# Hyperbolic relational message passing with GRU and graph convolution layers

A Trainium2 kernel in raw Bass, and a series of changes to it. Each change is traced through the code, then its result is given.

Edges are first bucketed by 128-node block with histogram matmuls, and their payload tiles are written to DRAM for eight later passes over 52 groups of 32 tiles. In the first two passes the tensor engine transposes one-hot matrices (`turn`), fetches head and relation rows with them (`fetch`), and later scatters the finished messages (`sum_group`), while the scalar engine empties the PSUM banks of `turn` and `fetch` in `steps` and answers function requests from the vector engine. The other passes gather rows by indirect DMA and scatter them in the same way; between passes, the blocks go, seven at a time, through GRU or convolution stages. Explicit semaphores order the handoffs between engines, two PSUM banks alternate per role in the passes, and `meet` is a barrier of all five engines.

## The inputs

The reference program's inputs, by name, type and shape:

~~~text
x: float32 [12500, 64]
src: int32 [200000]
dst: int32 [200000]
edge_type_33: int32 [200000]
edge_weight1: float32 [200000, 1]
L0_gnn_relation_emb: float32 [32, 64]
L1_gnn_msg_W: float32 [2, 64, 129]
L1_gnn_msg_b: float32 [2, 64]
L1_gnn_gru_Wih: float32 [2, 192, 64]
L1_gnn_gru_bih: float32 [2, 192]
L1_gnn_gru_Whh: float32 [2, 192, 64]
L1_gnn_gru_bhh: float32 [2, 192]
L2_gnn_W1_l: float32 [64, 16]
L2_gnn_b1: float32 [16]
L2_gnn_W1_r: float32 [64, 16]
L2_gnn_W2_l: float32 [16, 64]
L2_gnn_b2: float32 [64]
L2_gnn_W2_r: float32 [16, 64]
L3_gnn_W1_l: float32 [128, 64]
L3_gnn_b1: float32 [128]
L3_gnn_W1_r: float32 [128, 64]
L3_gnn_W2_l: float32 [64, 128]
L3_gnn_b2: float32 [64]
L3_gnn_W2_r: float32 [64, 128]
~~~

## The kernel

This version passes the check below. Parts that the changes do not touch are left out, as marked.

~~~python
import concourse.bass as bass
from concourse import mybir
from contextlib import ExitStack
FP32 = mybir.dt.float32
BF16 = mybir.dt.bfloat16
I32 = mybir.dt.int32
I16 = mybir.dt.int16
ALU = mybir.AluOpType
ACT = mybir.ActivationFunctionType
AX = mybir.AxisListType
P = 128
D = 64
N = 12500
NB = -(-N // P)
LAST = N - (NB - 1) * P
E = 200000
EP, EC = 125, E // 125
R = 32
G = 32
QG = G // 4
GROUPS = 52
TILES = GROUPS * G
assert TILES >= E // P + NB and GROUPS % 2 == 0
ITERS = GROUPS // 2
W = D + 2
TW = 100
C_EE, C_NE, C_A, C_PP = 96, 97, 98, 99
RW = D + 2
CH = 5
HC = 40
NCH = HC // CH
GITERS = EC // HC // 2
KB = 7
NITERS = NB // KB
assert NITERS * KB == NB
MIN_NORM = 1e-15
MAX_NORM = 1.0 - 0.004
ARTANH_MAX = 1.0 - 1e-7
LN_EPS = 1e-5
PASSES = 8
AHEAD = (2, 2)
SLOTS = 56
def build(nc, a, out):
    ctx = ExitStack()
    with ctx:
        def sb(name, shape, dt=FP32):
            return ctx.enter_context(nc.sbuf_tensor(name, shape, dt))
        def sem(name):
            return ctx.enter_context(nc.semaphore(name))
        payload = [nc.dram_tensor(f"payload_{k}", (TILES * P, 4), I32, kind="Internal").ap() for k in ("src", "dst")]
        block_rows = [nc.dram_tensor(f"block_rows_{k}", (2, TILES), I16, kind="Internal").ap() for k in ("src", "dst")]
        table_hyp = nc.dram_tensor("table_hyp", (NB * P, TW), FP32, kind="Internal").ap()
        table_lin = nc.dram_tensor("table_lin", (NB * P, D), FP32, kind="Internal").ap()
        xs = sb("xs", [P, NB, D])
        acc = sb("acc", [P, NB, W])
        tab = sb("tab", [P, NB, TW])
        rows = sb("rows", [P, 2, G, TW])
        onehot = sb("onehot", [P, 2, G, P])
        head0 = sb("head0", [P, G, TW])
        rel0 = sb("rel0", [P, G, RW])
        msg = sb("msg", [P, G, W])
        type_hot = sb("type_hot", [P, 2, G, R])
        sel_t = sb("sel_t", [P, 2, 4 * P])
        type_t = sb("type_t", [P, 2, P])
        pay = sb("pay", [P, 2, G, 4], I32)
        sc = sb("sc", [P, SLOTS, G])
# ... lines 67 to 75 left out
        relT = sb("relT", [D, R])
        relblk = sb("relblk", [P, 4, RW])
        flat_x = xs[:, :, :].rearrange("p b d -> p (b d)")
        head = [head0[:, :, :], flat_x[:, 0:G * TW].rearrange("p (t c) -> p t c", c=TW)]
        rel = [rel0[:, :, :], flat_x[:, G * TW:G * (TW + RW)].rearrange("p (t c) -> p t c", c=RW)]
        flat_rel = rel0[:, :, :].rearrange("p t c -> p (t c)")
        w_c1 = flat_rel[:, 0:2 * P].rearrange("p (l c) -> p l c", l=2)
        w_c2 = flat_rel[:, 2 * P:4 * P].rearrange("p (l c) -> p l c", l=2)
        w_cnt = flat_rel[0:D + 3, 6 * P:7 * P].rearrange("p (t c) -> p t c", t=2)
        b_c1 = flat_rel[:, 4 * P:4 * P + 2]
        b_c2 = flat_rel[:, 5 * P:6 * P].rearrange("p (l c) -> p l c", l=2)
        flat_head = head0[:, :, :].rearrange("p t c -> p (t c)")
        w_msg = flat_head[:, 0:2 * D].rearrange("p (t d) -> p t d", t=2)
        w_ih = flat_head[0:D + 1, 2 * D:8 * D].rearrange("p (t d) -> p t d", t=2)
        w_hh = flat_head[0:D + 1, 8 * D:14 * D].rearrange("p (t d) -> p t d", t=2)
        flat_rows = rows[:, :, :, :].rearrange("p a b c -> p (a b c)")
        big = flat_rows[:, 0:NB * D].rearrange("p (b d) -> p b d", d=D)
        y = tab[:, :, :].rearrange("p a b -> p (a b)")[:, 0:NB * D].rearrange("p (b d) -> p b d", d=D)
        flat_hot = onehot[:, :, :, :].rearrange("p a b c -> p (a b c)")
        hist = flat_hot.bitcast(BF16)[0:EP, 0:2 * HC * NB].rearrange("p (h c b) -> p h c b", h=2, b=NB)
        flat_tab = tab[:, :, :].rearrange("p a b -> p (a b)")
        edges_in = flat_tab.bitcast(I32)[0:EP, 0:4 * EC].rearrange("p (k c) -> p k c", k=4)
        stage = flat_rows.bitcast(I32)[0:EP, 0:2 * HC * 4].rearrange("p (h c k) -> p h c k", h=2, k=4)
        keyf = flat_rows.bitcast(BF16)[0:EP, 800:800 + EC]
        addr = flat_rows.bitcast(I32)[0:EP, 2100:2100 + 2 * HC].rearrange("p (h c) -> p h c", h=2)
        posf = flat_rows[0:EP, 2200:2200 + HC]
        posi = flat_rows.bitcast(I32)[0:EP, 2250:2250 + 4 * HC].rearrange("p (k c) -> p k c", k=4)
        picked = flat_rows[0:EP, 2500:2500 + CH * NB].rearrange("p (c b) -> p c b", b=NB)
        start_f = flat_rows[:, 3000:3000 + CH * NB].rearrange("p (c b) -> p c b", b=NB)
        count_f = flat_rows[:, 3500:3500 + CH * NB].rearrange("p (c b) -> p c b", b=NB)
        bucket = flat_rows[:, 4000:4000 + 6 * NB].rearrange("p (k b) -> p k b", b=NB)
        bucket_i = flat_rows.bitcast(I32)[:, 4600:4600 + 2 * NB].rearrange("p (k b) -> p k b", b=NB)
        TPP = TILES // P
        tile_no = flat_rows[:, 4800:4800 + TPP]
        tile_blk = flat_rows[:, 4820:4820 + TPP]
        tile_off = flat_rows.bitcast(I16)[:, 2 * 4840:2 * 4840 + 2 * TPP].rearrange("p (k t) -> p k t", k=2)
        tile_cmp = flat_rows[:, 4900:4900 + TPP * NB].rearrange("p (t b) -> p t b", b=NB)
        fill = msg[:, :, :].rearrange("p a b -> p (a b)").bitcast(I32)[:, 0:G * 4].rearrange("p (t k) -> p t k", k=4)
        hot = flat_hot
        def part(width, at=[0]):
            v = hot[:, at[0]:at[0] + KB * width].rearrange("p (b c) -> p b c", c=width)
            at[0] += KB * width
            return v
        st_us, st_xs = [part(P), part(P)], [part(D + 3), part(D + 3)]
        st_uT, st_xT, st_hT, st_g, st_o = part(P), part(P), part(P), part(256), part(D)
        st_u = st_us[0]
        bank = [ctx.enter_context(nc.psum_tensor(f"bank{i}", [P, 512], FP32)) for i in range(8)]
        ps_sel, ps_rel, ps_head, ps_sum = bank[0:2], bank[2:4], bank[4:6], bank[6:8]
        ps_type = [b[:, 3 * P:4 * P] for b in ps_sum]
        tick = {k: sem(f"tick_{k}") for k in ("sp", "pool", "dve", "act", "pe")}
        arrived = sem("arrived")
        loads = sem("loads")
        stores = sem("stores")
        cleared = sem("cleared")
        x_again = sem("x_again")
        S = {}
        for k in range(2):
            for n in ("hist_counted", "start_ready", "ranked", "rank_read", "staged", "hot_ready"):
                S[n, k] = sem(f"{n}_{k}")
            S["sent", k] = [sem(f"sent_{k}_{h}") for h in range(2)]
            for n in ("norms_asked", "norms_done", "q_staged", "q_transposed", "q_copied", "q_made", "q_kept"):
                S[n, k] = sem(f"{n}_{k}")
        for n in range(PASSES):
            S["loaded", n] = [sem(f"loaded_{n}_{h}") for h in range(2)]
# ... lines 140 to 142 left out
            if n < 2:
                for m in ("transposed", "sel_copied", "fetched", "fetch_copied", "asked", "answered", "coefficients", "mixed"):
                    S[m, n] = sem(f"{m}_{n}")
        for n in range(4):
            for m in ("blk_staged", "blk_transposed", "blk_copied", "blk_mid", "blk_mid_kept", "blk_made", "blk_act", "blk_act2", "blk_back"):
                S[m, n + 10] = sem(f"{m}_{n}")
        block = ctx.enter_context(nc.Block())
        EPB = 5
        def over(v, w):
            return v.unsqueeze(2).to_broadcast([v.shape[0], v.shape[1], w])
        def meet(eng, k):
            eng.drain().then_inc(arrived, 1)
            eng.wait_ge(arrived, EPB * k)
        def await_reg(eng, who, s, v):
            eng.wait_ge(s, v)
            eng.sem_inc(tick[who], 1)
        pv = [p.rearrange("(g q t) k -> g q t k", q=P, t=G) for p in payload]
        B_CONST, B_G = 1, [2, 3]
        b_next = 4
        BN = {}
# ... lines 163 to 167 left out
        def run(n):
            q = [next(slot) for _ in range(n)][0]
            return sc[:, q:q + n, :]
        NN, YY, Q4, RN, T1, T2, BB, CC, CN, NR, DN, RD = (run(n) for n in (2, 2, 4, 2, 2, 2, 2, 4, 2, 2, 2, 2))
        PA, PB, MS, EW, EO, SQ, RS = (run(n) for n in (2, 2, 2, 4, 4, 2, 2))
        OM, KC, XY, DD, DC, U1, U2, U3, A1, B1 = (run(1)[:, 0, :] for _ in range(10))
        @block.sync
        def _(sp):
# ... lines 176 to 206 left out
            def load_rowoff(k):
                nonlocal n
                sp.dma_start(rowoff[0:1, :, :].rearrange("p k t -> p (k t)"),
                             block_rows[k].rearrange("k t -> (k t)").unsqueeze(0)).then_inc(loads, 16)
                n += 1
                sp.wait_ge(loads, n * 16)
            def run_pass(m, k):
                with sp.Fori(0, ITERS) as i:
                    for h in range(2):
                        await_reg(sp, "sp", S["rows_free", m], 2 * i + (h + 1))
                        sp.dma_start(pay[:, h, :, :],
                                     pv[k][bass.ds(2 * i + h, 1)].rearrange("a q t k -> (a q) t k")).then_inc(S["loaded", m][h], 16)
                sp.wait_ge(S["loaded", m][1], ITERS * 16)
                sp.wait_ge(S["loaded", m][0], ITERS * 16)
                meet(sp, BN[f"pass{m}"])
            def store_table(dst, srcv):
                nonlocal stored
                sp.dma_start(dst.rearrange("(b p) c -> p b c", p=P), srcv).then_inc(stores, 16)
                stored += 16
                sp.wait_ge(stores, stored)
            load_rowoff(0)
            sp.wait_ge(S["q_kept", 0], NITERS)
            store_table(table_hyp, tab[:, :, :])
            meet(sp, BN["prep0"])
            run_pass(0, 0)
            sp.wait_ge(S["q_kept", 1], NITERS)
            store_table(table_hyp, tab[:, :, :])
            meet(sp, BN["hop0"])
# ... lines 235 to 258 left out
            run_pass(2, 0)
            sp.wait_ge(S["blk_back", 10], NITERS + 1)
            store_table(table_lin, y)
            meet(sp, BN["gru0"])
            run_pass(3, 0)
            sp.wait_ge(S["blk_back", 11], NITERS + 2)
            store_table(table_lin, xs[:, :, :])
            load_rowoff(1)
            meet(sp, BN["gru1"])
            for l in range(2):
                run_pass(4 + 2 * l, 1)
                sp.wait_ge(S["blk_back", 12 + l], NITERS)
                store_table(table_lin, big)
                meet(sp, BN[f"c{l}a"])
                run_pass(5 + 2 * l, 1)
                if l == 0:
                    sp.wait_ge(S["blk_back", 12], NITERS + 1)
                    store_table(table_lin, xs[:, :, :])
                    meet(sp, BN["c0b"])
                else:
                    sp.wait_ge(S["blk_back", 13], NITERS + 1)
                    sp.dma_start(out[0:(NB - 1) * P, :].rearrange("(b p) d -> p b d", p=P), xs[:, 0:NB - 1, :]).then_inc(stores, 16)
                    sp.dma_start(out[(NB - 1) * P:N, :], xs[0:LAST, NB - 1, :]).then_inc(stores, 16)
# ... lines 282 to 285 left out
        def _(pool):
# ... lines 287 to 301 left out
            def gather(m, i, h):
                table, width = (table_hyp, TW) if m < 2 else (table_lin, D)
                await_reg(pool, "pool", S["loaded", m][h], 16 * i + 16)
                await_reg(pool, "pool", S["rows_free", m], 2 * i + (h + 1))
                for t in range(G):
                    pool.indirect_dma_start(
                        out=rows[:, h, t, 0:width], out_offset=None, in_=table[:, :],
                        in_offset=bass.IndirectOffsetOnAxis(ap=pay[:, h, t, 0:1], axis=0)).then_inc(S["gathered", m][h], 16)
            def mix(m, g, h):
                hd, rl = head[h][:, :, 0:D], rel[h][:, :, 0:D]
                await_reg(pool, "pool", S["coefficients", m], g + 1)
                nc.gpsimd.tensor_tensor(rl, rl, over(EO[:, 3, :], D), ALU.mult).then_inc(S["mixed", m], 1)
                await_reg(pool, "pool", S["mixed", m], 2 * g + 1)
                await_reg(pool, "pool", S["rows_free", m], g + 3)
                nc.gpsimd.tensor_tensor(hd, hd, rl, ALU.add).then_inc(S["mixed", m], 1)
# ... lines 317 to 342 left out
            for l in range(2):
# ... lines 344 to 346 left out
                meet(pool, BN[f"c{l}b"])
        @block.tensor
        def _(pe):
            meet(pe, B_CONST)
            for k in range(2):
                totals = bank[0]
                def count(h, first):
                    for c in range(NCH):
                        last = nc.tensor.matmul(totals[:, 0:CH * NB], ones_bf[0:EP, :],
                                                hist[:, h, c * CH:c * CH + CH, :].rearrange("p c b -> p (c b)"),
                                                start=first and c == 0, stop=False, skip_group_check=True)
                    last.then_inc(S["hist_counted", k], 1)
                for h in range(2):
                    pe.wait_ge(S["hot_ready", k], h + 1)
                    count(h, h == 0)
                with pe.Fori(0, GITERS - 1) as i:
                    for h in range(2):
                        await_reg(pe, "pe", S["hot_ready", k], 2 * i + (h + 3))
                        count(h, False)
                place = bank[1]
                pe.wait_ge(S["start_ready", k], 1)
                nc.tensor.matmul(place[0:EP, 0:CH * NB], ident[:, 0:EP], start_f.rearrange("p c b -> p (c b)"),
                                 start=True, stop=False, skip_group_check=True)
                with pe.Fori(0, GITERS) as i:
                    for h in range(2):
                        await_reg(pe, "pe", S["hot_ready", k], 2 * i + (h + 1 + 2 * GITERS))
                        for c in range(NCH):
                            hot_c = hist[:, h, c * CH:c * CH + CH, :].rearrange("p c b -> p (c b)")
                            nc.tensor.matmul(place[0:EP, 0:CH * NB], before[0:EP, 0:EP], hot_c,
                                             start=False, stop=False, skip_group_check=True).then_inc(S["ranked", k], 1)
                            await_reg(pe, "pe", S["rank_read", k], (2 * i + h) * NCH + (c + 1))
                            nc.tensor.matmul(place[0:EP, 0:CH * NB], notbefore[0:EP, 0:EP], hot_c,
                                             start=False, stop=False, skip_group_check=True)
                meet(pe, B_G[k])
            meet(pe, BN["x"])
            def make_q(k):
                with pe.Fori(0, NITERS) as i:
                    await_reg(pe, "pe", S["q_staged", k], i + 1)
                    for j in range(KB):
                        last = nc.tensor.transpose(bank[j // 4][0:D, (j % 4) * P:(j % 4) * P + P], st_u[:, j, 0:D], ident[:, :])
                    last.then_inc(S["q_transposed", k], 1)
                    await_reg(pe, "pe", S["q_copied", k], i + 1)
                    for j in range(KB):
                        last = nc.tensor.matmul(bank[2][:, j * R:j * R + R], st_uT[0:D, j, :], relT[:, :], start=True, stop=True)
                    last.then_inc(S["q_made", k], 1)
            regs = [pe.alloc_register(f"head_block_{j}") for j in range(4)]
            def turn(m, g, h, q):
                for j in range(4):
                    nc.tensor.transpose(ps_sel[q % 2][:, j * P:j * P + P], onehot[:, h, 4 * q + j, :], ident[:, :])
                nc.tensor.transpose(ps_type[q % 2], type_hot[:, h, 4 * q:4 * q + 4, :].rearrange("p a b -> p (a b)"),
                                    ident[:, :]).then_inc(S["transposed", m], 1)
            def fetch(m, g, h, q):
                pe.load(regs, rowoff[0:1, 1, bass.ds(g * G + 4 * q, 4)])
                await_reg(pe, "pe", S["fetch_copied", m], g * QG + (q + 1))
                await_reg(pe, "pe", S["sel_copied", m], g * QG + (q + 1))
                for j in range(4):
                    b = pe.snap(regs[j], min_val=0, max_val=(NB - 1) * TW)
                    nc.tensor.matmul(ps_head[q % 2][:, j * TW:j * TW + TW], sel_t[:, q % 2, j * P:j * P + P],
                                     flat_tab[:, bass.ds(b, TW)], start=True, stop=True)
                nc.tensor.matmul(ps_rel[q % 2][:, 0:4 * RW], type_t[:, q % 2, :],
                                 relblk[:, :, :].rearrange("p a b -> p (a b)"),
                                 start=True, stop=True).then_inc(S["fetched", m], 1)
            def fetch_group(m, g, h):
                await_reg(pe, "pe", S["hot_made", m], g + 1)
                turn(m, g, h, 0)
                for q in range(1, QG):
                    turn(m, g, h, q)
                    fetch(m, g, h, q - 1)
                fetch(m, g, h, QG - 1)
            def sum_group(m, g, h):
                hyp = m < 2
                if hyp:
                    await_reg(pe, "pe", S["answered", m], 5 * g + 5)
                for q in range(QG):
                    await_reg(pe, "pe", S["accumulated", m], g * QG + (q + 1))
                    for j in range(4):
                        t = 4 * q + j
                        mv = head[h][:, t, 0:W] if hyp else rows[:, h, t, 0:W]
                        last = nc.tensor.matmul(ps_sum[q % 2][:, j * W:j * W + W], onehot[:, h, t, :], mv, start=True, stop=True)
                    last.then_inc(S["scattered", m], 1)
            def run_pass(m):
                if m < 2:
                    fetch_group(m, 0, 0)
                    with pe.Fori(0, ITERS - 1) as i:
                        fetch_group(m, 2 * i + 1, 1)
                        sum_group(m, 2 * i, 0)
# ... lines 433 to 437 left out
                else:
                    with pe.Fori(0, ITERS) as i:
                        for h in range(2):
                            await_reg(pe, "pe", S["hot_made", m], 2 * i + (h + 1))
# ... lines 442 to 444 left out
            def gru(t):
                s = 10 + t
                def turn_blocks(step, h):
                    await_reg(pe, "pe", S["blk_staged", s], step + 1)
                    for j in range(KB):
                        nc.tensor.transpose(bank[j // 4][:, (j % 4) * P:(j % 4) * P + P], st_us[h][:, j, :], ident[:, :])
                    for j in range(KB):
                        last = nc.tensor.transpose(bank[2 + j // 4][0:D + 3, (j % 4) * P:(j % 4) * P + P], st_xs[h][:, j, :], ident[:, :])
                    last.then_inc(S["blk_transposed", s], 1)
                def gates(step):
                    await_reg(pe, "pe", S["blk_copied", s], step + 1)
                    for j in range(KB):
                        o = bank[4 + j // 4][0:D, (j % 4) * P:(j % 4) * P + P]
                        nc.tensor.matmul(o, w_msg[:, t, :], st_uT[:, j, :], start=True, stop=False)
                        last = nc.tensor.matmul(o, w_cnt[:, t, :], st_xT[0:D + 3, j, :], start=False, stop=True)
                    last.then_inc(S["blk_mid", s], 1)
                    await_reg(pe, "pe", S["blk_mid_kept", s], step + 1)
                    for j in range(KB):
                        bk, o = bank[4 + j // 2], (j % 2) * 256
                        nc.tensor.matmul(bk[:, o:o + P], st_hT[0:D + 1, j, :], w_ih[:, t, 0:P], start=True, stop=False)
                        nc.tensor.matmul(bk[:, o:o + P], st_xT[0:D + 1, j, :], w_hh[:, t, 0:P], start=False, stop=True)
                        nc.tensor.matmul(bk[:, o + P:o + P + D], st_hT[0:D + 1, j, :], w_ih[:, t, P:3 * D], start=True, stop=True)
                        last = nc.tensor.matmul(bk[:, o + P + D:o + 256], st_xT[0:D + 1, j, :], w_hh[:, t, P:3 * D], start=True, stop=True)
                    last.then_inc(S["blk_made", s], 1)
                turn_blocks(0, 0)
                with pe.Fori(0, NITERS // 2 - 1) as i:
                    gates(2 * i)
                    turn_blocks(2 * i + 1, 1)
                    gates(2 * i + 1)
                    turn_blocks(2 * i + 2, 0)
                gates(NITERS - 2)
                turn_blocks(NITERS - 1, 1)
                gates(NITERS - 1)
            def conv(l):
                s = 12 + l
                with pe.Fori(0, NITERS) as i:
                    await_reg(pe, "pe", S["blk_staged", s], i + 1)
                    for j in range(KB):
                        last = nc.tensor.transpose(bank[j // 4][:, (j % 4) * P:(j % 4) * P + P], st_u[:, j, :], ident[:, :])
                    last.then_inc(S["blk_transposed", s], 1)
                    await_reg(pe, "pe", S["blk_copied", s], i + 1)
                    for j in range(KB):
                        last = nc.tensor.matmul(bank[2 + j // 4][:, (j % 4) * P:(j % 4) * P + P], w_c1[:, l, :], st_uT[:, j, :],
                                                start=True, stop=True)
                    last.then_inc(S["blk_mid", s], 1)
                    await_reg(pe, "pe", S["blk_mid_kept", s], i + 1)
                    for j in range(KB):
                        last = nc.tensor.matmul(bank[4 + j // 4][:, (j % 4) * P:(j % 4) * P + P], st_hT[:, j, :], w_c2[:, l, :],
                                                start=True, stop=True)
                    last.then_inc(S["blk_made", s], 1)
# ... lines 495 to 515 left out
        def _(act):
# ... lines 517 to 520 left out
            def norms(k):
                act.wait_ge(S["norms_asked", k], 1)
                if k == 0:
                    nc.scalar.activation(relblk[:, :, D + 1], relblk[:, :, D], ACT.Sqrt)
                nc.scalar.activation(stat[:, 1, :], stat[:, 0, :], ACT.Sqrt).then_inc(S["norms_done", k], 1)
                act.wait_ge(S["norms_asked", k], 2)
                nc.scalar.activation(stat[:, 2, :], stat[:, 1, :], ACT.Tanh).then_inc(S["norms_done", k], 1)
            def make_q(k):
                with act.Fori(0, NITERS) as i:
                    await_reg(act, "act", S["q_transposed", k], i + 1)
                    nc.scalar.copy(st_uT[0:D, 0:4, :], bank[0][0:D, :].rearrange("p (b c) -> p b c", c=P))
                    nc.scalar.copy(st_uT[0:D, 4:KB, :], bank[1][0:D, 0:(KB - 4) * P].rearrange("p (b c) -> p b c", c=P)
                                   ).then_inc(S["q_copied", k], 1)
            def run_pass(m):
                if m >= 2:
                    meet(act, BN[f"pass{m}"])
                    return
                act.sem_inc(S["fetch_copied", m], 2)
                def steps(g, h):
                    def copy_sel(q):
                        await_reg(act, "act", S["transposed", m], g * QG + (q + 1))
                        nc.scalar.copy(sel_t[:, q % 2, :], ps_sel[q % 2][:, :])
                        nc.scalar.copy(type_t[:, q % 2, :], ps_type[q % 2]).then_inc(S["sel_copied", m], 1)
                    def copy_fetch(q):
                        await_reg(act, "act", S["fetched", m], g * QG + (q + 1))
                        nc.scalar.copy(head[h][:, 4 * q:4 * q + 4, :].rearrange("p a b -> p (a b)"), ps_head[q % 2][:, 0:4 * TW])
                        nc.scalar.copy(rel[h][:, 4 * q:4 * q + 4, :].rearrange("p a b -> p (a b)"),
                                       ps_rel[q % 2][:, 0:4 * RW]).then_inc(S["fetch_copied", m], 1)
                    copy_sel(0)
                    for q in range(1, QG):
                        copy_sel(q)
                        copy_fetch(q - 1)
                        yield
                    copy_fetch(QG - 1)
                    yield
                def answer(g, h, n, o, iv, f):
                    await_reg(act, "act", S["asked", m], 4 * g + n)
                    nc.scalar.activation(o, iv, f).then_inc(S["answered", m], 1)
                def group(g, h, ahead):
                    answer(g, h, 1, T1, T1, ACT.Tanh)
                    for _ in range(AHEAD[0]):
                        next(ahead, None)
                    answer(g, h, 2, U1, U2, ACT.Sqrt)
                    for _ in range(AHEAD[1]):
                        next(ahead, None)
                    answer(g, h, 3, SQ, SQ, ACT.Sqrt)
# ... lines 567 to 571 left out
                for _ in steps(0, 0):
                    pass
                with act.Fori(0, ITERS - 1) as i:
                    group(2 * i, 0, steps(2 * i + 1, 1))
                    group(2 * i + 1, 1, steps(2 * i + 2, 0))
# ... lines 577 to 579 left out
            def root(k, c):
                act.wait_ge(S["norms_asked", k], c)
                nc.scalar.activation(stat[:, 1, :], stat[:, 0, :], ACT.Sqrt).then_inc(S["norms_done", k], 1)
# ... lines 583 to 595 left out
            def copy_turned(s, both):
                nc.scalar.copy(st_uT[:, 0:4, :], bank[0][:, :].rearrange("p (b c) -> p b c", c=P))
                last = nc.scalar.copy(st_uT[:, 4:KB, :], bank[1][:, 0:(KB - 4) * P].rearrange("p (b c) -> p b c", c=P))
                if both:
                    nc.scalar.copy(st_xT[0:D + 3, 0:4, :], bank[2][0:D + 3, :].rearrange("p (b c) -> p b c", c=P))
                    last = nc.scalar.copy(st_xT[0:D + 3, 4:KB, :], bank[3][0:D + 3, 0:(KB - 4) * P].rearrange("p (b c) -> p b c", c=P))
                last.then_inc(S["blk_copied", s], 1)
            def gru(t):
                s = 10 + t
                def turned(step):
                    await_reg(act, "act", S["blk_transposed", s], step + 1)
                    copy_turned(s, True)
                def gates(step, more):
                    await_reg(act, "act", S["blk_mid", s], step + 1)
                    nc.scalar.copy(st_hT[0:D, 0:4, :], bank[4][0:D, :].rearrange("p (b c) -> p b c", c=P))
                    nc.scalar.copy(st_hT[0:D, 4:KB, :], bank[5][0:D, 0:(KB - 4) * P].rearrange("p (b c) -> p b c", c=P)
                                   ).then_inc(S["blk_mid_kept", s], 1)
                    await_reg(act, "act", S["blk_made", s], step + 1)
                    await_reg(act, "act", S["blk_back", s], step + 1)
                    for b in range(4):
                        w = min(2, KB - 2 * b)
                        v = bank[4 + b][:, 0:w * 256].rearrange("p (b c) -> p b c", c=256)
                        nc.scalar.activation(st_g[:, 2 * b:2 * b + w, 0:P], v[:, :, 0:P], ACT.Sigmoid)
                        last = nc.scalar.copy(st_g[:, 2 * b:2 * b + w, P:256], v[:, :, P:256])
                    last.then_inc(S["blk_act", s], 1)
                    if more:
                        turned(step + 1)
                    await_reg(act, "act", S["blk_act2", s], step + 1)
                    nc.scalar.activation(st_o[:, :, :], st_g[:, :, P:P + D], ACT.Tanh).then_inc(S["blk_act", s], 1)
                turned(0)
                with act.Fori(0, NITERS // 2 - 1) as i:
                    gates(2 * i, True)
                    gates(2 * i + 1, True)
                gates(NITERS - 2, True)
                gates(NITERS - 1, False)
                if t == 1:
                    act.wait_ge(S["blk_act2", s], NITERS + 1)
                    nc.scalar.activation(stat[:, 1, :], stat[:, 0, :], ACT.Sqrt).then_inc(S["blk_act", s], 1)
            def conv(l):
                s = 12 + l
                with act.Fori(0, NITERS) as i:
                    await_reg(act, "act", S["blk_transposed", s], i + 1)
                    copy_turned(s, False)
                    await_reg(act, "act", S["blk_mid", s], i + 1)
                    nc.scalar.activation(st_hT[:, 0:4, :], bank[2][:, :].rearrange("p (b c) -> p b c", c=P), ACT.Relu, bias=b_c1[:, l:l + 1])
                    nc.scalar.activation(st_hT[:, 4:KB, :], bank[3][:, 0:(KB - 4) * P].rearrange("p (b c) -> p b c", c=P), ACT.Relu,
                                         bias=b_c1[:, l:l + 1]).then_inc(S["blk_mid_kept", s], 1)
            run_pass(2)
            gru(0)
# ... lines 645 to 657 left out
        def _(dve):
            V = nc.vector
            def tt(o, x, y_, op, last=True):
                r = V.tensor_tensor(o, x, y_, op)
                if last:
                    dve.drain()
                return r
            def ts(o, x, c1, op1, c2=None, op2=None):
                if op2 is None:
                    V.tensor_scalar(o, x, c1, None, op1)
                else:
                    V.tensor_scalar(o, x, c1, c2, op1, op2)
                dve.drain()
            def stt(o, x, c, y_, o1, o2):
                V.scalar_tensor_tensor(out=o, in0=x, scalar=c, in1=y_, op0=o1, op1=o2)
                dve.drain()
            def recip(o, x):
                V.reciprocal(o, x)
                dve.drain()
            def rsum(o, x):
                V.reduce_sum(o, x, axis=AX.X)
                dve.drain()
# ... lines 680 to 697 left out
            TY = keyf
# ... lines 699 to 707 left out
            def make_hist(h, c0):
                V.tensor_tensor(hist[:, h, :, :], over(keyf[:, bass.ds(c0, HC)], NB),
                                iota_bf[0:EP, :].unsqueeze(1).to_broadcast([EP, HC, NB]), ALU.is_equal)
# ... lines 711 to 783 left out
            def squares(v, o):
                tt(big, v, v, ALU.mult)
                rsum(o, big)
# ... lines 787 to 808 left out
            def ask(m):
                dve.drain().then_inc(S["asked", m], 1)
            def answered(m, g, n):
                await_reg(dve, "dve", S["answered", m], 5 * g + n)
            def both(v):
                return v.unsqueeze(1).to_broadcast([P, 2, G])
            def four(v):
                return v.unsqueeze(1).to_broadcast([P, 4, G])
            def messages(m, g, h, between, meanwhile):
# ... lines 818 to 821 left out
                MUL, ADD, SUB, MAX = ALU.mult, ALU.add, ALU.subtract, ALU.max
                SH, HY, RT = Q4[:, 0:2, :], Q4[:, 1:3, :], Q4[:, 2:4, :]
# ... lines 824 to 827 left out
                def ttl(o, x, y_, op):
                    TT(o, x, y_, op)
                    level()
# ... lines 831 to 977 left out
            def make_hot(m, i, h):
                await_reg(dve, "dve", S["loaded", m][h], 16 * i + 16)
                V.tensor_tensor(onehot[:, h, :, :], over(pay[:, h, :, 1], P),
                                iota[:, :].unsqueeze(1).to_broadcast([P, G, P]), ALU.is_equal)
                if m < 2:
                    V.tensor_tensor(type_hot[:, h, :, :], over(pay[:, h, :, 2], R),
                                    iota[:, 1:R + 1].unsqueeze(1).to_broadcast([P, G, R]), ALU.is_equal)
                dve.drain().then_inc(S["hot_made", m], 1)
            def add_sums(m, g):
                for q in range(QG):
                    if q % 4 == 0:
                        dve.load(regs, rowoff[0:1, 0, bass.ds(g * G + 4 * q, 16)])
                    await_reg(dve, "dve", S["scattered", m], g * QG + (q + 1))
                    for j in range(4):
                        b = dve.snap(regs[4 * (q % 4) + j], min_val=0, max_val=(NB - 1) * W)
                        V.tensor_tensor(flat_acc[:, bass.ds(b, W)], flat_acc[:, bass.ds(b, W)],
                                        ps_sum[q % 2][:, j * W:j * W + W], ALU.add)
                        if j < 3:
                            dve.drain()
                    dve.drain().then_inc(S["accumulated", m], 1)
            def hyp_group(m, i, h, between, meanwhile):
                await_reg(dve, "dve", S["gathered", m][h], (i + 1) * (G * 16))
                await_reg(dve, "dve", S["fetch_copied", m], (2 * i + h) * QG + (QG + 2))
                messages(m, 2 * i + h, h, between, meanwhile)
            def run_pass(m):
# ... lines 1003 to 1014 left out
                else:
                    with dve.Fori(0, ITERS) as i:
                        for h in range(2):
                            make_hot(m, i, h)
                            await_reg(dve, "dve", S["gathered", m][h], (i + 1) * (G * 16))
                            add_sums(m, 2 * i + h)
                            dve.sem_inc(S["rows_free", m], 1)
                meet(dve, BN[f"pass{m}"])
            def hop(k, n0):
                ts(stat[:, 2, :], acc[:, :, D], 1.0, ALU.max)
                recip(stat[:, 2, :], stat[:, 2, :])
                tt(acc[:, :, 0:D], acc[:, :, 0:D], over(stat[:, 2, :], D), ALU.mult)
                squares(acc[:, :, 0:D], stat[:, 0, :])
                dve.drain().then_inc(S["norms_asked", k], 1)
                dve.wait_ge(S["norms_done", k], n0)
                ts(stat[:, 1, :], stat[:, 1, :], 1e-12, ALU.max)
                recip(stat[:, 2, :], stat[:, 1, :])
                tt(acc[:, :, 0:D], acc[:, :, 0:D], over(stat[:, 2, :], D), ALU.mult)
            def layernorm(v, ask_s, done_s, done_n):
                rsum(stat[:, 2, :], v)
                ts(stat[:, 2, :], stat[:, 2, :], 1.0 / D, ALU.mult)
                tt(v, v, over(stat[:, 2, :], D), ALU.subtract)
                squares(v, stat[:, 0, :])
                ts(stat[:, 0, :], stat[:, 0, :], 1.0 / D, ALU.mult, LN_EPS, ALU.add)
                dve.drain().then_inc(ask_s, 1)
                dve.wait_ge(done_s, done_n)
                recip(stat[:, 1, :], stat[:, 1, :])
                tt(xs[:, :, :], v, over(stat[:, 1, :], D), ALU.mult)
# ... lines 1043 to 1051 left out
            run_pass(1)
            V.memset(xs[64:128, NB - 1, :], 0.0)
            V.memset(flat_rel[:, 0:7 * P], 0.0)
            dve.drain().then_inc(cleared, 1)
            hop(1, 3)
            dve.wait_ge(x_again, 28 * 16)
            stt(acc[:, :, 0:D], tab[:, :, 0:D], 0.5, acc[:, :, 0:D], ALU.mult, ALU.add)
            stt(acc[:, :, 0:D], xs[:, :, :], 1.25, acc[:, :, 0:D], ALU.mult, ALU.add)
            layernorm(acc[:, :, 0:D], S["norms_asked", 1], S["norms_done", 1], 4)
            V.memset(rows[:, :, :, D:W], 1.0)
            meet(dve, BN["hop1"])
            meet(dve, BN["tab2"])
            def gru(t):
                s = 10 + t
                xin = xs if t == 0 else y
                dve.sem_inc(S["blk_back", s], 1)
                V.memset(st_hT[D:D + 1, :, :], 1.0)
                for h in range(2):
                    V.memset(st_xs[h][:, :, D:D + 1], 1.0)
                dve.drain()
                def stage_blocks(step, h):
                    bl, st_x, st_n = bass.ds(step * KB, KB), st_xs[h], st_us[h]
                    V.tensor_copy(st_x[:, :, 0:D], xin[:, bl, :])
                    V.tensor_copy(st_x[:, :, D + 1:D + 3], degree[:, bl, :])
                    V.tensor_copy(st_n[:, :, 0:D], acc[:, bl, 0:D])
                    dve.drain()
                    V.tensor_tensor(st_n[:, :, D:P], st_x[:, :, 0:D], st_x[:, :, D + 1:D + 2].to_broadcast([P, KB, D]), ALU.mult)
                    dve.drain().then_inc(S["blk_staged", s], 1)
                def finish(step, h):
                    bl, st_x = bass.ds(step * KB, KB), st_xs[h]
                    await_reg(dve, "dve", S["blk_act", s], 2 * step + 1)
                    tt(st_g[:, :, P + D:256], st_g[:, :, P + D:256], st_g[:, :, 0:D], ALU.mult)
                    tt(st_g[:, :, P:P + D], st_g[:, :, P:P + D], st_g[:, :, P + D:256], ALU.add)
                    dve.drain().then_inc(S["blk_act2", s], 1)
                    await_reg(dve, "dve", S["blk_act", s], 2 * step + 2)
                    tt(st_x[:, :, 0:D], st_x[:, :, 0:D], st_g[:, :, D:P], ALU.mult)
                    ts(st_g[:, :, D:P], st_g[:, :, D:P], -1.0, ALU.mult, 1.0, ALU.add)
                    tt(st_o, st_o, st_g[:, :, D:P], ALU.mult)
                    V.tensor_tensor(y[:, bl, :], st_o, st_x[:, :, 0:D], ALU.add)
                    dve.drain().then_inc(S["blk_back", s], 1)
                stage_blocks(0, 0)
                with dve.Fori(0, NITERS // 2 - 1) as i:
                    stage_blocks(2 * i + 1, 1)
                    finish(2 * i, 0)
                    stage_blocks(2 * i + 2, 0)
                    finish(2 * i + 1, 1)
                stage_blocks(NITERS - 1, 1)
                finish(NITERS - 2, 0)
                finish(NITERS - 1, 1)
                if t == 1:
                    tt(y, y, xs[:, :, :], ALU.add)
                    layernorm(y, S["blk_act2", s], S["blk_act", s], 2 * NITERS + 1)
                    dve.drain().then_inc(S["blk_back", s], 1)
                V.memset(rows[:, :, :, D:W], 1.0)
            def conv_a(l):
# ... lines 1107 to 1109 left out
                tt(acc[:, :, 0:D], acc[:, :, 0:D], over(stat[:, 4, :], D), ALU.mult)
                with dve.Fori(0, NITERS) as i:
                    bl = bass.ds(i * KB, KB)
                    V.tensor_copy(st_u[:, :, 0:D], acc[:, bl, 0:D])
# ... lines 1114 to 1116 left out
                    for b, w in ((0, 4), (4, KB - 4)):
                        v = bank[4 + b // 4][:, 0:w * P].rearrange("p (b c) -> p b c", c=P)
                        V.tensor_copy(big[:, bass.ds(i * KB + b, w), :], v[:, :, 0:D])
                        V.tensor_copy(y[:, bass.ds(i * KB + b, w), :], v[:, :, D:P])
                    dve.drain().then_inc(S["blk_back", s], 1)
            def conv_b(l):
                s = 12 + l
                tt(acc[:, :, 0:D], acc[:, :, 0:D], over(stat[:, 4, :], D), ALU.mult)
                tt(y, y, acc[:, :, 0:D], ALU.add)
                tt(y, y, b_c2[:, l, :].unsqueeze(1).to_broadcast([P, NB, D]), ALU.add)
                tt(y, y, xs[:, :, :], ALU.add)
                layernorm(y, S["blk_act2", s], S["blk_act", s], 1)
                dve.drain().then_inc(S["blk_back", s], 1)
                V.memset(rows[:, :, :, D:W], 1.0)
            run_pass(2)
# ... lines 1132 to 1145 left out
def kernel(**inputs):
# ... lines 1147 to 1161 left out
    x["iota"] = _np.tile(_np.arange(P, dtype=_np.float32), (P, 1))
# ... lines 1163 to 1165 left out
    for name, v in x.items():
        v = _np.ascontiguousarray(v)
        arrays[f"in_{name}"] = v
        aps[name] = nc.dram_tensor(f"in_{name}", v.shape, _mybir.dt.from_np(v.dtype), kind="ExternalInput").ap()
    out = nc.dram_tensor("out_0", (N, D), _mybir.dt.float32, kind="ExternalOutput").ap()
# ... lines 1171 to 1174 left out
~~~

## The check

Each version is built for the chip and then run in the instruction-level simulator with its race detector on. The run must end, and the outputs must be finite and agree with the reference within bounds. A version can fail by a data race (a PSUM bank conflict among them), a semaphore race, a deadlock, NaN or inf, wrong values, a read of memory that it has not written, or a refusal by the build. The simulator fills memory that was never written with NaN and refuses most reads of bytes that still belong to an earlier tile.

## Change 1, to the kernel above

~~~diff
--- before.py
+++ after.py
@@ -38,7 +38,7 @@
 ARTANH_MAX = 1.0 - 1e-7
 LN_EPS = 1e-5
 PASSES = 8
-AHEAD = (2, 2)
+AHEAD = (2, 1)
 SLOTS = 56
 def build(nc, a, out):
     ctx = ExitStack()
@@ -121,7 +121,7 @@
         st_u = st_us[0]
         bank = [ctx.enter_context(nc.psum_tensor(f"bank{i}", [P, 512], FP32)) for i in range(8)]
         ps_sel, ps_rel, ps_head, ps_sum = bank[0:2], bank[2:4], bank[4:6], bank[6:8]
-        ps_type = [b[:, 3 * P:4 * P] for b in ps_sum]
+        ps_all = bank
         tick = {k: sem(f"tick_{k}") for k in ("sp", "pool", "dve", "act", "pe")}
         arrived = sem("arrived")
         loads = sem("loads")
@@ -391,19 +391,19 @@
                     last.then_inc(S["q_made", k], 1)
             regs = [pe.alloc_register(f"head_block_{j}") for j in range(4)]
             def turn(m, g, h, q):
+                await_reg(pe, "pe", S["fetch_copied", m], g * QG + (q + 1))
                 for j in range(4):
                     nc.tensor.transpose(ps_sel[q % 2][:, j * P:j * P + P], onehot[:, h, 4 * q + j, :], ident[:, :])
-                nc.tensor.transpose(ps_type[q % 2], type_hot[:, h, 4 * q:4 * q + 4, :].rearrange("p a b -> p (a b)"),
+                nc.tensor.transpose(ps_rel[q % 2][:, 0:P], type_hot[:, h, 4 * q:4 * q + 4, :].rearrange("p a b -> p (a b)"),
                                     ident[:, :]).then_inc(S["transposed", m], 1)
             def fetch(m, g, h, q):
                 pe.load(regs, rowoff[0:1, 1, bass.ds(g * G + 4 * q, 4)])
-                await_reg(pe, "pe", S["fetch_copied", m], g * QG + (q + 1))
                 await_reg(pe, "pe", S["sel_copied", m], g * QG + (q + 1))
                 for j in range(4):
                     b = pe.snap(regs[j], min_val=0, max_val=(NB - 1) * TW)
                     nc.tensor.matmul(ps_head[q % 2][:, j * TW:j * TW + TW], sel_t[:, q % 2, j * P:j * P + P],
                                      flat_tab[:, bass.ds(b, TW)], start=True, stop=True)
-                nc.tensor.matmul(ps_rel[q % 2][:, 0:4 * RW], type_t[:, q % 2, :],
+                nc.tensor.matmul(ps_rel[q % 2][:, P:P + 4 * RW], type_t[:, q % 2, :],
                                  relblk[:, :, :].rearrange("p a b -> p (a b)"),
                                  start=True, stop=True).then_inc(S["fetched", m], 1)
             def fetch_group(m, g, h):
@@ -540,12 +540,12 @@
                     def copy_sel(q):
                         await_reg(act, "act", S["transposed", m], g * QG + (q + 1))
                         nc.scalar.copy(sel_t[:, q % 2, :], ps_sel[q % 2][:, :])
-                        nc.scalar.copy(type_t[:, q % 2, :], ps_type[q % 2]).then_inc(S["sel_copied", m], 1)
+                        nc.scalar.copy(type_t[:, q % 2, :], ps_rel[q % 2][:, 0:P]).then_inc(S["sel_copied", m], 1)
                     def copy_fetch(q):
                         await_reg(act, "act", S["fetched", m], g * QG + (q + 1))
                         nc.scalar.copy(head[h][:, 4 * q:4 * q + 4, :].rearrange("p a b -> p (a b)"), ps_head[q % 2][:, 0:4 * TW])
                         nc.scalar.copy(rel[h][:, 4 * q:4 * q + 4, :].rearrange("p a b -> p (a b)"),
-                                       ps_rel[q % 2][:, 0:4 * RW]).then_inc(S["fetch_copied", m], 1)
+                                       ps_rel[q % 2][:, P:P + 4 * RW]).then_inc(S["fetch_copied", m], 1)
                     copy_sel(0)
                     for q in range(1, QG):
                         copy_sel(q)
~~~

The type transposes move from the `ps_sum` banks to the first `P` columns of `ps_rel`, the relation product shifts behind them, the `fetch_copied` wait moves from `fetch` to `turn`, and `AHEAD` becomes `(2, 1)`. Two things are to be checked: whether each `ps_rel` bank is fully read before `turn` or `fetch` rewrites it, and whether the moved `fetch_copied` wait can always be met given the order of `steps`.

`act.sem_inc(S["fetch_copied", m], 2)` and one increment per `copy_fetch` make the count 2 plus copies. Number the quarters n = 8g + q. `turn` n waits for n + 1, hence for `copy_fetch` n - 2, whose increment sits on the copy reading that same bank, `ps_rel[q % 2]`. `fetch` n follows `turn` n on the tensor engine and waits for `sel_copied` n + 1, carried by the copy of columns 0:128 into `type_t`. Its product fills columns 128:392 of 512, those `copy_fetch` reads. Each rewrite thus follows its reads.

The tensor engine issues `fetch` n - 2 before `turn` n, also across groups, since `fetch_group` ends with `fetch(m, g, h, QG - 1)`. In `steps`, `copy_fetch` q - 2 stands before `copy_sel` q, the first copy needing `turn` q. Turns 0 and 1 need 1 and 2, which the initial increment supplies.

`AHEAD` puts one step fewer before the third `answer`. `turn` and `fetch` wait on no `answered`, and `hyp_group` counts only copies through its own group, none of the postponed ones. It needs all eight copies of that group, and each `steps` object goes to one `group` call, the first to the loop `for _ in steps(0, 0):`, so one group's copies are all issued before the next group's begin. The moved wait is always met.

Verdict: it passes the check.

Result: the version passed the check.

## Change 2, on top of change 1

~~~diff
--- before.py
+++ after.py
@@ -1064,7 +1064,6 @@
             def gru(t):
                 s = 10 + t
                 xin = xs if t == 0 else y
-                dve.sem_inc(S["blk_back", s], 1)
                 V.memset(st_hT[D:D + 1, :, :], 1.0)
                 for h in range(2):
                     V.memset(st_xs[h][:, :, D:D + 1], 1.0)
~~~

The vector engine's `gru` no longer adds one to `blk_back` before it sets up the staging tiles. Two things are to be checked: whether the scalar engine's wait for `step + 1` on `blk_back` in `gates` can be met before `finish` needs `blk_act` of that step, and whether `blk_back` still reaches the totals the sync engine awaits before `store_table`.

In the scalar engine's `gates(step, more)`, the wait for `blk_back` at `step + 1` stands before the activations into `st_g`, whose last copy raises `blk_act`. In the version it starts from, the removed line supplied the first count. Now the first increment is the last line of `finish`, at the end of step 0.

At step 0 the tensor engine delivers `blk_mid` and `blk_made`, and the scalar engine reaches its `blk_back` wait needing 1, finding 0. The vector engine has staged the blocks of steps 0 and 1 and stands at the top of `finish(0, 0)`, needing `blk_act` at 1, also 0. Each holds the increment the other needs, so the circle is closed. The tensor engine turns the blocks of step 1 and stops in `gates` on `blk_copied` at 2, which `turned(1)` would raise behind the scalar engine's wait.

The totals are a second fault: 14 calls of `finish` give 14, and the sync engine awaits `NITERS + 1` = 15 before `store_table`. The circle comes first, since it stops step 0 before any `finish` completes.

Verdict: it deadlocks.

Result: the version deadlocked.

~~~text
DeadlockException: Deadlock detected!
simulate(): machine quiescent with 5 timeline(s) still parked — deadlock:
  Core 0: ACT waits for DVE, DVE waits for ACT.
  The program has branches, so an instruction said to be still to come may never run.
  Core 0: ACT is stuck at I-9369 (EventSemaphore, just before kernel.py:618): blk_back_0 (Sem228) is 0 and must be >= 1. DVE I-14996 (Drain, just before kernel.py:1073) would add 1, but comes 16 instructions after I-14971, where DVE is stuck; 3 more instructions would add to it.
  Core 0: DVE is stuck at I-14971 (EventSemaphore, just before kernel.py:661): blk_act_0 (Sem226) is 0 and must be >= 1. ACT I-9377 (TensorCopy, kernel.py:619) would add 1, but comes 9 instructions after I-9369, where ACT is stuck; 7 more instructions would add to it.
[cut]
~~~

## Change 3, to the kernel above

~~~diff
--- before.py
+++ after.py
@@ -397,7 +397,6 @@
                                     ident[:, :]).then_inc(S["transposed", m], 1)
             def fetch(m, g, h, q):
                 pe.load(regs, rowoff[0:1, 1, bass.ds(g * G + 4 * q, 4)])
-                await_reg(pe, "pe", S["fetch_copied", m], g * QG + (q + 1))
                 await_reg(pe, "pe", S["sel_copied", m], g * QG + (q + 1))
                 for j in range(4):
                     b = pe.snap(regs[j], min_val=0, max_val=(NB - 1) * TW)
~~~

`fetch` no longer waits on `fetch_copied` before its matmuls and keeps only the wait on `sel_copied`. Two things are to be checked: whether `sel_copied` at `g * QG + (q + 1)` implies that `copy_fetch` has finished reading the `ps_head` and `ps_rel` banks being rewritten, and whether that ordering also holds from one group's last `copy_fetch` to the next group's `copy_sel(0)`.

Number the quarters n = 8g + q. `fetch` n rewrites `ps_head[q % 2]` and `ps_rel[q % 2]`, last read by `copy_fetch` n - 2. Inside a group `steps` issues `copy_sel(q)` and then `copy_fetch(q - 1)`, so `copy_fetch` n - 2 stands before `copy_sel` n. `sel_copied` reaches n + 1 on the second copy of `copy_sel` n. The PSUM page of the Trainium skill calls ScalarE's queue strict FIFO and says increments attached to an engine instruction fire on completion. The remaining wait thus covers both earlier reads.

At a boundary, n - 2 is quarter 6 of the previous group for `copy_sel(0)` and quarter 7 for `copy_sel(1)`. `hyp_group` awaits `(2 * i + h) * QG + (QG + 2)`, the initial 2 plus eight copies for every group so far, and each `steps` object is handed to one `group` call, so all eight are issued inside it. The first group is drained by `for _ in steps(0, 0):`. Both quarters therefore precede the next group's `copy_sel(0)`, and the order holds there. Quarters 0 and 1 of group 0 have no earlier reader in the pass.

Verdict: it passes the check.

Result: the version passed the check.
